# A change to a kernel

A Trainium2 kernel in raw Bass. Each change is traced through the code before it is run; then its result is given, and at the end why.

## The inputs

From the reference program:

~~~python
kernel_name = 'mk_prb_d1_jaxref_r4_38bd3c'
_drawn_inputs = setup_inputs
def setup_inputs(seed: int=0):
    np.random.seed(seed)
    _w = jnp.asarray
    def _L0_attn_setup():
        import jax, jax.numpy as jnp
        import numpy as np
        K_FACTOR = 0.5
        key = jax.random.key(seed)
        k1, k2, k3, k4 = jax.random.split(key, 4)
        B, S, H, I = (1, 512, 1024, 2752)
        x = jax.random.normal(k1, (B, S, H), dtype=jnp.float32)
        w_gate = jax.random.normal(k2, (I, H), dtype=jnp.float32) * 0.02
        w_up = jax.random.normal(k3, (I, H), dtype=jnp.float32) * 0.02
        w_down = jax.random.normal(k4, (H, I), dtype=jnp.float32) * 0.02
        return {'x': x, 'w_gate': w_gate, 'w_up': w_up, 'w_down': w_down}
    _L0_attn_in = _L0_attn_setup()
    def _L0_ffn_setup():
        import jax, jax.numpy as jnp
        import numpy as np
        HID, INT, LAT, NE, K = (1024, 2048, 512, 8, 2)
        LN_EPS = 1e-05
        def _layernorm(x, gamma, beta):
            mu = jnp.mean(x, axis=-1, keepdims=True)
            var = jnp.var(x, axis=-1, keepdims=True)
            return (x - mu) * jax.lax.rsqrt(var + LN_EPS) * gamma + beta
        key = jax.random.key(seed)
        ks = jax.random.split(key, 8)
        s = lambda d: 1.0 / np.sqrt(d)
        return {'hidden_states': jax.random.normal(ks[0], (4, 512, HID), jnp.float32), 'gate_w': jax.random.normal(ks[1], (HID, NE), jnp.float32) * s(HID), 'up_w': jax.random.normal(ks[2], (HID, INT), jnp.float32) * s(HID), 'down_w': jax.random.normal(ks[3], (INT, HID), jnp.float32) * s(INT), 'fc1_w': jax.random.normal(ks[4], (HID, LAT), jnp.float32) * s(HID), 'fc2_w': jax.random.normal(ks[5], (LAT, HID), jnp.float32) * s(LAT), 'expert_w': jax.random.normal(ks[6], (LAT, LAT), jnp.float32), 'ln_gamma': jnp.ones((HID,), jnp.float32), 'ln_beta': jnp.zeros((HID,), jnp.float32)}
    _L0_ffn_in = _L0_ffn_setup()
    _d = {'L0_attn_x': _L0_attn_in['x'], 'L0_attn_w_gate': _L0_attn_in['w_gate'], 'L0_attn_w_up': _L0_attn_in['w_up'], 'L0_attn_w_down': _L0_attn_in['w_down'], 'L0_ffn_gate_w': _L0_ffn_in['gate_w'], 'L0_ffn_up_w': _L0_ffn_in['up_w'], 'L0_ffn_down_w': _L0_ffn_in['down_w'], 'L0_ffn_fc1_w': _L0_ffn_in['fc1_w'], 'L0_ffn_fc2_w': _L0_ffn_in['fc2_w'], 'L0_ffn_expert_w': _L0_ffn_in['expert_w'], 'L0_ffn_ln_gamma': _L0_ffn_in['ln_gamma'], 'L0_ffn_ln_beta': _L0_ffn_in['ln_beta']}
    _x0 = _d['L0_attn_x']
    _d['L0_attn_x'] = jax.random.normal(jax.random.fold_in(jax.random.key(seed), 1), (4, 512, 1024), dtype=_x0.dtype)
    del _x0
    return _d
def setup_inputs(seed=0):
    import zlib
    import numpy as np
    out = dict(_drawn_inputs(seed))
    spreads = {'L0_ffn_ln_gamma': (1.0, 0.2), 'L0_ffn_ln_beta': (0.0, 0.1)}
    factors = {}
    for name, (base, spread) in spreads.items():
        noise = np.random.default_rng([zlib.crc32(name.encode()), seed]).standard_normal(out[name].shape)
        drawn = base * np.exp(spread * noise) if base else spread * noise
        out[name] = jnp.asarray(drawn.astype(out[name].dtype))
    for name, factor in factors.items():
        out[name] = (out[name] * factor).astype(out[name].dtype)
    return out
~~~

## The kernel

This version passes the check below. Parts that the changes do not touch are left out, as marked.

~~~python
from contextlib import ExitStack
import numpy as np
import concourse.bass as bass
from concourse import mybir
F32 = mybir.dt.float32
F32R = mybir.dt.float32r
I32 = mybir.dt.int32
U8 = mybir.dt.uint8
BF16 = mybir.dt.bfloat16
I16 = mybir.dt.int16
ALU = mybir.AluOpType
ACT = mybir.ActivationFunctionType
AX = mybir.AxisListType
P = 128
N = 512
TOKENS, HID = 2048, 1024
GATED, SHARED, LATENT, EXPERTS = 2752, 2048, 512, 8
KEPT = GATED - GATED // 2
EPS = 1e-5
TILES = N // P
BLOCKS = TOKENS // N
HK = HID // P
LK = LATENT // P
GK = -(-GATED // P)
LAST = GATED - (GK - 1) * P
PAD = P - LAST
GC = -(-GATED // N)
TAIL = GATED - (GC - 1) * N
SC = SHARED // N
RING = 4
BITS = 31
STEPS = [(("gate", c), HK) for c in range(GC)]
STEPS += [(("latent", 0), HK), (("hidden", 0), HK), (("hidden", 1), HK),
          (("routed", 0), LK), (("routed", 1), LK), (("shared", 0), HK), (("shared", 1), HK),
          (("hidden", 2), HK), (("hidden", 3), HK), (("up", GC - 2), HK), (("shared", 2), HK), (("shared", 3), HK)]
STEPS += [(("up", c), HK) for c in range(GC - 2)]
STEPS += [(("out", 0), GK), (("out", 1), GK)]
GROUPS = [GC - 2, GC - 1, *range(GC - 2)]
CHUNKS = [c for g in GROUPS for c in range(4 * g, min(4 * g + 4, GK))]
START, END, SET = {}, {}, {}
_m = 0
for _s, (_name, _n) in enumerate(STEPS):
    START[_name], END[_name], SET[_name] = _m, _m + _n - 1, _s % 2
    _m += _n
GRANULES = _m
ENDS = sorted(END.values())
INNER = GRANULES - len(STEPS)
TURN_AFTER = [5, 9, 13, 17]
AHEAD = 4
TURN_LEAD = 5
FILLED, USE = {}, {}
USES = [0] * 8
def _fill(key, bank):
    FILLED[key] = len(FILLED)
    USE[key] = (bank, USES[bank])
    USES[bank] += 1
for _name, _n in STEPS[:-2]:
    if _name == STEPS[-3][0]:
        for _c in range(AHEAD):
            _fill(("turn", 0, _c), _c)
    for _t in range(TILES):
        _fill((*_name, _t), 4 * SET[_name] + _t)
for _k in range(GK):
    if _k + AHEAD < GK:
        _fill(("turn", 0, _k + AHEAD), 4 + (_k + AHEAD) % 4)
for _t in range(TILES):
    _fill(("out", 0, _t), _t)
for _t in range(TILES):
    for _h in range(2):
        _fill(("token", _t, _h), 2 * (_t % 2) + _h)
for _t in range(TILES):
    _fill(("out", 1, _t), 4 + _t)
FILLS = len(FILLED)
FIRST = [("token", 0), ("token", 1), ("weights", 0), ("token", 2), ("token", 3), ("weights", 1)]
FIRST_AT, _m = {}, 0
for _key in FIRST:
    FIRST_AT[_key] = _m
    _m += 2 if _key[0] == "token" else LK
FIRST_FILLS = _m
FIRST_USES = [2, 2, 2, 2, 2, 2, 2, 2]
def filled(b, key):
    return FIRST_FILLS + b * FILLS + FILLED[key] + 1
def emptied(b, key):
    bank, use = USE[key]
    return bank, 1 + FIRST_USES[bank] + b * USES[bank] + use + 1
def released(b, m):
    return RING + b * INNER + sum(1 for x in range(m + 1) if x not in ENDS)
UP0, OUT0, OUT1 = START[("up", 0)], START[("out", 0)], START[("out", 1)]
HIGH_FROM = {"latent": 0, "hidden": LK, "turn": LK + SC * TILES, "token": LK + SC * TILES + GK}
HIGHS = LK + SC * TILES + GK + 2 * TILES
def highs(b, kind, n):
    return 2 * TILES + b * HIGHS + HIGH_FROM[kind] + n
READ_AT = {END[name] + RING: name for name, _ in STEPS if name[0] in ("gate", "latent", "routed", "shared")}
READ_UP_AT = {END[("up", g)] + (1 if g == GROUPS[-1] else RING): ("up", g) for g in range(GC - 1)}
SEARCH_AT = {END[("gate", GC - 1)] + RING + 1: 0}
while len(SEARCH_AT) < BITS:
    _last = max(SEARCH_AT)
    SEARCH_AT[_last + (3 if len(SEARCH_AT) % 4 else 4)] = len(SEARCH_AT)
SEARCH_FROM, SEARCH_END = min(SEARCH_AT), max(SEARCH_AT) + 3
MASK_AT = {max(SEARCH_END + 1 + i, END[("up", g)] + RING + 1 if g < GC - 1 else 0): g
           for i, g in enumerate(GROUPS[:-1])}
MASK_AT[OUT0 + 3] = GROUPS[-1]
GATED_AT = {OUT0 - TURN_LEAD + c: c for c in range(GK)}
TURNED_AT = {OUT0 - TURN_LEAD + 3 + c: c for c in range(AHEAD)}
TURNED_AT.update({OUT0 + c: c for c in range(AHEAD, GK)})
assert len(GATED_AT) == GK and len(MASK_AT) == GC
READ_HIDDEN_AT = {END[("hidden", i)] + RING: ("hidden", i) for i in range(SC)}
HIDDEN_AT = {END[("hidden", i)] + RING + t: (i, t) for i in range(SC) for t in range(TILES)}
GPSIMD_HI = [m for m in range(SEARCH_FROM, OUT0) if m % 3 == 1]
NORM_AT = [OUT0 + 2 + 3 * t for t in range(TILES)]
TOKENS_AT = [OUT0 + 18, OUT0 + 20, OUT1 + 10, OUT1 + 14]
RESIDUAL_LOAD = [UP0 + 2, UP0 + 3, NORM_AT[0] + 3, NORM_AT[1] + 3]
TOKENS_LOAD = [OUT0 + 14, OUT0 + 15, OUT1 + 7, OUT1 + 11]
VECTOR_TILES = (0, 1)
SCALAR_TILES = tuple(t for t in range(TILES) if t not in VECTOR_TILES)
NV, NS = len(VECTOR_TILES), len(SCALAR_TILES)
def scalar_his(b, m):
    return b * (GRANULES - len(GPSIMD_HI)) + sum(1 for x in range(m + 1) if x not in GPSIMD_HI)
def ring_slot_free(eng, raw_loaded, granule_used, bank_filled, b, m):
    eng.wait_ge(raw_loaded[m % RING], 16 * (b * (GRANULES // RING) + m // RING + 1))
    before = m - RING
    if before == -1:
        eng.wait_ge(bank_filled, FIRST_FILLS + b * FILLS)
    elif before < 0:
        eng.wait_ge(granule_used, b * INNER + RING + before + 2)
    elif before in ENDS:
        name = next(s for s in END if END[s] == before)
        eng.wait_ge(bank_filled, filled(b, (*name, TILES - 1)))
    else:
        eng.wait_ge(granule_used, released(b, before))
def searched(k):
    return 1 + k * (3 + NV)
SEARCHES = searched(BITS) + TILES + 4
def program(nc, x, w_gate, w_up, w_down, up_w, down_w, fc1_w, expert_w, fc2_w, gamma, beta, routed_w, y):
    ctx = ExitStack()
    with ctx:
        def sb(name, shape, dt):
            return ctx.enter_context(nc.sbuf_tensor(name, shape, dt))
        def over(name, shape, dt, offset):
            return nc.alloc_sbuf_tensor_at(name, shape, dt, offset=offset)
        def sem(name):
            return ctx.enter_context(nc.semaphore(name))
        size = GK * TILES * P * 4
        acc_at = -(-nc.sbuf_base // 32) * 32
        a_at = acc_at + TILES * HID * 4
        u_at = a_at + size
        rows_at = u_at + size
        sb("regions", [P, (TILES * HID * 4 + 2 * size + 2 * HID * 4) // 4], F32)
        acc = over("acc", [P, TILES, HID], F32, acc_at)
        rows = over("rows", [P, 2, HID], F32, rows_at)
        mag = over("mag", [P, GK, TILES, P], F32, a_at)
        prod = over("prod", [P, GK, TILES, P], F32, u_at)
        prod_t = [over("prod_t0", [P, GK, N], F32R, a_at), over("prod_t1", [P, GK, N], F32R, u_at)]
        hidden = [over(f"hidden{i}", [P, HK, N], F32R, u_at + i * HK * N * 4) for i in range(2)]
        squares = over("squares", [P, HK, N], F32, u_at + HK * N * 4)
        latent = [over("latent0", [P, LK, N], F32R, u_at + 2 * HK * N * 4), over("latent1", [P, LK, N], F32R, rows_at)]
        assert 2 * HK * N + LK * N <= (GK - 2) * TILES * P
        expert_raw = over("expert_raw", [P, LK, N], F32, a_at)
        fc2_raw = over("fc2_raw", [P, LK, HID], F32, a_at + LK * N * 4)
        expert = [over(f"expert{i}", [P, LK, N], F32R, a_at + (3 + i) * LK * N * 4) for i in range(2)]
        fc2 = [over(f"fc2_{i}", [P, LK, HID], F32R, u_at + i * LK * HID * 4) for i in range(2)]
        tok = [sb(f"tok{i}", [P, HK, N], F32R) for i in range(2)]
        raw = sb("raw", [P, RING, N], F32)
        w = [sb(f"w{i}", [P, RING, N], F32R) for i in range(2)]
        positive = sb("positive", [P, GK, TILES, P], U8)
        gamma_all = sb("gamma_all", [P, HID], F32)
        beta_all = sb("beta_all", [P, HID], F32)
        ident = sb("ident", [P, P], F32)
        junk_v = sb("junk_v", [P, GK, P], U8)
        junk_s = sb("junk_s", [P, GK, P], BF16)
        thr = sb("thr", [P, TILES], F32)
        cand = sb("cand", [P, TILES], F32)
        cnt = sb("cnt", [P, TILES], F32)
        step = sb("step", [P, TILES], F32)
        taken = sb("taken", [P, TILES], I32)
        extra = sb("extra", [P, TILES], F32)
        most = sb("most", [P, 32], F32)
        most_t = sb("most_t", [P, 32], F32)
        ties = sb("ties", [P, 1], I32)
        neg = sb("neg", [P, TILES], F32)
        top = sb("top", [P, TILES, 8], F32)
        route = sb("route", [P, TILES], F32)
        stats = sb("stats", [P, TILES, 2, 6], F32)
        mv = sb("mv", [P, TILES, 2], F32)
        var = sb("var", [P, TILES], F32)
        std = sb("std", [P, TILES], F32)
        rstd = sb("rstd", [P, TILES], F32)
        banks = [ctx.enter_context(nc.psum_tensor(f"bank{i}", [P, N], F32)) for i in range(8)]
        raw_loaded = [sem(f"raw_loaded{i}") for i in range(RING)]
        rows_loaded = [sem(f"rows_loaded{i}") for i in range(2)]
        consts_loaded = sem("consts_loaded")
        ident_ready = sem("ident_ready")
        hi_ready = sem("hi_ready")
        lo_ready = sem("lo_ready")
        granule_used = sem("granule_used")
        bank_filled = sem("bank_filled")
        bank_emptied = [sem(f"bank_emptied{i}") for i in range(8)]
        operand_hi = sem("operand_hi")
        hidden_lo = sem("hidden_lo")
        silu_done = sem("silu_done")
        signs_done = sem("signs_done")
        mag_ready = sem("mag_ready")
        route_ready = sem("route_ready")
        search = sem("search")
# ... lines 205 to 221 left out
        def source(m):
            name = max((s for s in START if START[s] <= m), key=lambda s: START[s])
            (kind, i), k = name, m - START[name]
            if kind in ("gate", "up"):
                width = N if i < GC - 1 else TAIL + EXPERTS + TAIL
                src = w_gate if kind == "gate" else w_up
                return src[k * P:(k + 1) * P, i * N:i * N + width], P, width
            if kind == "latent":
# ... lines 230 to 237 left out
            k = CHUNKS[k]
            n = P if k < GK - 1 else LAST
            return w_down[k * P:k * P + n, i * N:(i + 1) * N], n, N
        def rows_of(t):
            return rows[:, t % 2, :]
        block = ctx.enter_context(nc.Block())
        @block.sync
        def _(sp):
            def load_granule(m):
                src, n, width = source(m % GRANULES)
                if m == START[("routed", 0)]:
                    sp.wait_ge(routed_stored, 16)
                sp.dma_start(raw[0:n, m % RING, 0:width], src).then_inc(raw_loaded[m % RING], 16)
            def load_rows(b, t):
                sp.dma_start(rows_of(t), x[bass.ds(((b % BLOCKS) * TILES + t) * P, P), :])\
                  .then_inc(rows_loaded[t % 2], 16)
# ... lines 254 to 267 left out
            with sp.Fori(0, BLOCKS) as b:
                for m in range(GRANULES):
                    sp.wait_ge(lo_ready, b * GRANULES + m + 1)
                    load_granule(m + RING)
                    for t in range(TILES):
                        if m == RESIDUAL_LOAD[t]:
                            if t < 2:
                                sp.wait_ge(bank_filled, filled(b, ("routed", 1, TILES - 1)))
                            else:
                                sp.wait_ge(apply_step, b * 4 * TILES + 4 * (t - 1))
                            load_rows(b, t)
                        if m == TOKENS_LOAD[t]:
                            if t < 2:
                                sp.wait_ge(apply_step, b * 4 * TILES + 4 * (t + 3))
                            else:
                                sp.wait_ge(bank_filled, filled(b, ("token", t - 2, 1)))
                            load_rows(b + 1, t)
# ... lines 285 to 294 left out
        def _(pool):
# ... lines 296 to 299 left out
            for k in range(LK):
# ... lines 301 to 304 left out
                for h in range(2):
                    s = slice(h * N, (h + 1) * N)
                    pool.tensor_tensor(fc2[1][:, k, s], fc2_raw[:, k, s], fc2[0][:, k, s],
                                       ALU.subtract).then_inc(first_lo, 1)
            with pool.Fori(0, BLOCKS) as b:
                for m in range(GRANULES):
                    _, n, width = source(m)
                    r = m % RING
                    words, hi, lo = (v[0:n, r, 0:width] for v in (raw, *w))
                    if m in GPSIMD_HI:
                        ring_slot_free(pool, raw_loaded, granule_used, bank_filled, b, m)
                        pool.sem_inc(gpsimd_turn, 1)
                        pool.tensor_scalar(hi, words, 1.0, 1.0, ALU.mult, ALU.mult).then_inc(gpsimd_hi, 1)
                        pool.wait_ge(gpsimd_hi, b * len(GPSIMD_HI) + GPSIMD_HI.index(m) + 1)
                    else:
                        pool.wait_ge(hi_ready, scalar_his(b, m))
                    pool.tensor_tensor(lo, words, hi, ALU.subtract).then_inc(lo_ready, 1)
                    if m in HIDDEN_AT:
                        i, t = HIDDEN_AT[m]
# ... lines 324 to 327 left out
                    if m in GATED_AT:
                        c = CHUNKS[GATED_AT[m]]
                        pool.wait_ge(masked, (b * GC + GROUPS.index(c // 4) + 1) * TILES)
                        pool.tensor_tensor(prod[:, c, :, :], prod[:, c, :, :], mag[:, c, :, :],
                                           ALU.mult).then_inc(prod_ready, 1)
        @block.scalar
        def _(act):
            def split(b, m):
                _, n, width = source(m)
                r = m % RING
                ring_slot_free(act, raw_loaded, granule_used, bank_filled, b, m)
                act.activation(w[0][0:n, r, 0:width], raw[0:n, r, 0:width], ACT.Copy).then_inc(hi_ready, 1)
            def standard(e, t):
                act.wait_ge(norm_step, 5 * e + 5)
                act.activation(std[:, t:t + 1], var[:, t:t + 1], ACT.Sqrt).then_inc(std_ready, 1)
            def count(b, k, n, t):
                act.wait_ge(search, b * SEARCHES + searched(k) + 1)
                if k or n:
                    act.wait_ge(counted, (b * BITS + k) * NS + n)
                act.activation(junk_s[:, :, :], mag[:, :, t, :], ACT.Sign, scale=-1.0,
                               bias=cand[:, t:t + 1], accum_out=cnt[:, t:t + 1]).then_inc(counted, 1)
            def turn_tokens(t, fills):
                for h in range(2):
                    act.wait_ge(bank_filled, fills[h])
                    half = HK // 2
                    act.activation(tok[0][:, h * half:(h + 1) * half, t * P:(t + 1) * P],
                                   banks[2 * (t % 2) + h][:, :].rearrange("p (k n) -> p k n", n=P),
                                   ACT.Copy).then_inc(operand_hi, 1)
            def read_step(b, name):
                kind, i = name
                if kind == "routed" and i == 0:
                    act.wait_ge(stored, 16 * (b * TILES + 1))
                    act.wait_ge(route_ready, (b + 1) * (TILES + 1))
                for t in range(TILES):
                    bank = USE[(*name, t)][0]
                    if kind == "gate":
                        act.wait_ge(bank_filled, filled(b, (*name, t)))
                        if i < GC - 1:
                            act.activation(mag[:, 4 * i:4 * i + 4, t, :],
                                           banks[bank][:, :].rearrange("p (k n) -> p k n", n=P),
                                           ACT.Silu).then_inc(bank_emptied[bank], 1)
                        else:
                            act.activation(mag[:, GK - 2, t, :], banks[bank][:, 0:P], ACT.Silu).then_inc(silu_done, 1)
                            act.activation(mag[:, GK - 1, t, 0:LAST], banks[bank][:, P:P + LAST],
                                           ACT.Silu).then_inc(silu_done, 1)
                    if kind == "latent":
                        act.wait_ge(bank_filled, filled(b, (*name, t)))
                        act.activation(latent[0][:, t, :], banks[bank][:, :], ACT.Copy).then_inc(operand_hi, 1)
                    if kind == "hidden":
                        act.wait_ge(bank_filled, filled(b, (*name, t)))
                        act.activation(squares[:, i % 2 * TILES + t, :], banks[bank][:, :],
                                       ACT.Relu).then_inc(bank_emptied[bank], 1)
                    if kind == "routed":
                        act.wait_ge(bank_filled, filled(b, (*name, t)))
                        act.activation(acc[:, t, i * N:(i + 1) * N], banks[bank][:, :], ACT.Copy,
                                       scale=route[:, t:t + 1]).then_inc(bank_emptied[bank], 1)
            def square_hidden(b, i, t):
                bank, value = emptied(b, ("hidden", i, t))
                n = i % 2 * TILES + t
                act.wait_ge(bank_emptied[bank], value)
                act.activation(hidden[0][:, n, :], squares[:, n, :], ACT.Square).then_inc(operand_hi, 1)
            act.sem_inc(stored, 16)
            def first_parts(k):
                act.wait_ge(first_loaded, 32)
                act.activation(expert[0][:, k, :], expert_raw[:, k, :], ACT.Copy).then_inc(first_hi, 1)
                act.activation(fc2[0][:, k, :], fc2_raw[:, k, :], ACT.Copy).then_inc(first_hi, 1)
            def first_copy(h):
                for t in range(LK):
                    act.wait_ge(bank_filled, FIRST_AT[("weights", h)] + t + 1)
                    act.activation(acc[:, t, h * N:(h + 1) * N], banks[4 + t][:, :], ACT.Copy).then_inc(bank_emptied[4 + t], 1)
            def first_tokens(t):
                turn_tokens(t, [FIRST_AT[("token", t)] + 1, FIRST_AT[("token", t)] + 2])
# ... lines 400 to 413 left out
            with act.Fori(0, BLOCKS) as b:
                for m in range(GRANULES):
                    if m not in GPSIMD_HI:
                        split(b, m)
                    for at in (READ_AT, READ_HIDDEN_AT):
                        if m in at:
                            read_step(b, at[m])
                    if m in HIDDEN_AT:
                        square_hidden(b, *HIDDEN_AT[m])
                    for n, t in enumerate(SCALAR_TILES):
                        if m - n in SEARCH_AT:
                            count(b, SEARCH_AT[m - n], n, t)
                    for t in range(TILES):
                        if m == NORM_AT[t]:
# ... lines 428 to 432 left out
                    if m in TURNED_AT:
                        i = TURNED_AT[m]
                        c, bank = CHUNKS[i], USE[("turn", 0, i)][0]
                        n = P if c < GK - 1 else LAST
                        act.wait_ge(bank_filled, filled(b, ("turn", 0, i)))
                        act.activation(prod_t[0][0:n, c, :], banks[bank][0:n, :], ACT.Copy).then_inc(operand_hi, 1)
        @block.tensor
        def _(pe):
            def product(out, left, right, first, last):
                pe.matmul(out, left[0], right[0], start=first, stop=False)
                pe.matmul(out, left[0], right[1], start=False, stop=False)
                return pe.matmul(out, left[1], right[0], start=False, stop=last)
            def wait_bank(b, key):
                bank, value = emptied(b, key)
                pe.wait_ge(bank_emptied[bank], value - 1)
            def turn_token(t):
                for h in range(2):
                    for k in range(HK // 2):
                        last = pe.transpose(banks[2 * (t % 2) + h][:, k * P:(k + 1) * P],
                                            rows_of(t)[:, (h * HK // 2 + k) * P:(h * HK // 2 + k + 1) * P], ident[:, :])
                    last.then_inc(bank_filled, 1)
            def turn_product(b, i):
                c, bank = CHUNKS[i], USE[("turn", 0, i)][0]
                wait_bank(b, ("turn", 0, i))
                pe.wait_ge(prod_ready, b * GK + i + 1)
                for t in range(TILES):
                    last = pe.transpose(banks[bank][:, t * P:(t + 1) * P], prod[:, c, t, :], ident[:, :])
                last.then_inc(bank_filled, 1)
            def granule(b, name, k, count):
# ... lines 462 to 478 left out
                for t in range(TILES):
                    if k == 0:
                        wait_bank(b, (*name, t))
                    out = banks[USE[(*name, t)][0]]
                    s = slice(t * P, (t + 1) * P)
                    if kind in ("gate", "up"):
                        last = product(out[:, 0:width], [p[:, k, s] for p in tok], right, k == 0, k == count - 1)
                    elif kind in ("latent", "hidden"):
                        last = product(out[:, :], [p[:, r, s] for p in w], [p[:, k, :] for p in tok],
                                       k == 0, k == count - 1)
                    else:
                        left = {"routed": latent, "shared": hidden, "out": prod_t}[kind]
                        c = CHUNKS[k] if kind == "out" else k
                        last = product(out[:, :], [p[0:n, c, s] for p in left], right, k == 0, k == count - 1)
                    if k == count - 1:
# ... lines 494 to 500 left out
            for kind, i in FIRST:
                if kind == "token":
# ... lines 503 to 506 left out
                    turn_token(i)
                else:
                    for k in range(LK):
                        pe.wait_ge(first_lo, 3 * k + 2 + i)
# ... lines 511 to 517 left out
            with pe.Fori(0, BLOCKS) as b:
                for name, count in STEPS:
                    for k in range(count):
                        granule(b, name, k, count)
                        if 0 <= START[name] + k - (OUT0 - TURN_LEAD) < AHEAD:
                            turn_product(b, START[name] + k - (OUT0 - TURN_LEAD))
                        if name == ("out", 0) and k + AHEAD < GK:
                            turn_product(b, k + AHEAD)
# ... lines 526 to 532 left out
        def _(dve):
            def moments(e, t, src):
                dve.wait_ge(norm_step, 5 * e + 1)
                for h in range(2):
                    dve.bn_stats(stats[:, t, h, :], src[:, h * N:(h + 1) * N]).then_inc(norm_step, 1)
                dve.drain()
                dve.bn_aggr(mv[:, t, :], stats[:, t, :, :]).then_inc(norm_step, 1)
                dve.wait_ge(norm_step, 5 * e + 4)
                dve.tensor_scalar(var[:, t:t + 1], mv[:, t, 1:2], EPS, None, ALU.add).then_inc(norm_step, 1)
            def inverse(e, t):
                dve.wait_ge(std_ready, e + 1)
                dve.reciprocal(rstd[:, t:t + 1], std[:, t:t + 1]).then_inc(norm_step, 1)
                dve.wait_ge(norm_step, 5 * e + 6)
            def normalise(e, t, loads):
                dve.wait_ge(rows_loaded[t % 2], 16 * loads)
                moments(e, t, rows_of(t))
                inverse(e, t)
                dve.tensor_scalar(rows_of(t), rows_of(t), mv[:, t, 0:1], rstd[:, t:t + 1], ALU.subtract,
                                  ALU.mult).then_inc(tokens_ready, 1)
            def turn_tokens(t, highs):
                for h in range(2):
                    half = HK // 2
                    bank = 2 * (t % 2) + h
                    s = slice(t * P, (t + 1) * P)
                    dve.wait_ge(operand_hi, highs + h + 1)
                    dve.tensor_tensor(tok[1][:, h * half:(h + 1) * half, s],
                                      banks[bank][:, :].rearrange("p (k n) -> p k n", n=P),
                                      tok[0][:, h * half:(h + 1) * half, s], ALU.subtract).then_inc(bank_emptied[bank], 1)
            def read_gate(b, c):
                if c < GC - 1:
                    for t in range(TILES):
                        bank, value = emptied(b, ("gate", c, t))
                        dve.wait_ge(bank_emptied[bank], value)
                    parts = [(slice(4 * c, 4 * c + 4), slice(0, P))]
                else:
                    dve.wait_ge(silu_done, (b + 1) * 2 * TILES)
                    parts = [(GK - 2, slice(0, P)), (GK - 1, slice(0, LAST))]
                for i, (ks, ns) in enumerate(parts):
                    dve.tensor_scalar(positive[:, ks, :, ns], mag[:, ks, :, ns], 0.0, 2.0, ALU.is_ge,
                                      ALU.mult).then_inc(signs_done, 1)
                    dve.wait_ge(signs_done, b * (GC + 1) + c + i + 1)
                    bits = mag[:, ks, :, ns].bitcast(I32)
                    dve.tensor_scalar(bits, bits, 0x7FFFFFFF, None, ALU.bitwise_and).then_inc(mag_ready, 1)
            def read_logits(b):
                for t in range(TILES):
                    bank = USE[("gate", GC - 1, t)][0]
                    dve.max(top[:, t, :], banks[bank][:, TAIL:TAIL + EXPERTS]).then_inc(route_ready, 1)
                dve.wait_ge(route_ready, b * (TILES + 1) + TILES)
                dve.tensor_tensor(route[:, :], top[:, :, 0], top[:, :, 1], ALU.add).then_inc(route_ready, 1)
            def read_step(b, name):
                kind, i = name
                if kind == "gate":
                    read_gate(b, i)
                    if i == GC - 1:
                        read_logits(b)
                        dve.memset(mag[:, GK - 1, :, LAST:P], -1.0).then_inc(mag_ready, 1)
                        dve.memset(prod[:, GK - 1, :, LAST:P], 0.0).then_inc(mag_ready, 1)
                        for t in range(TILES):
                            bank = USE[("gate", GC - 1, t)][0]
                            for ks, ns, first in ((GK - 2, slice(0, P), TAIL + EXPERTS),
                                                  (GK - 1, slice(0, LAST), TAIL + EXPERTS + P)):
                                ins = dve.scalar_tensor_tensor(
                                    out=prod[:, ks, t, ns], in0=positive[:, ks, t, ns], scalar=-1.0,
                                    in1=banks[bank][:, first:first + ns.stop], op0=ALU.add, op1=ALU.mult)
                                ins.then_inc(bank_emptied[bank] if ks == GK - 1 else kept, 1)
                for t in range(TILES):
                    key = (*name, t)
                    bank, value = USE[key][0], emptied(b, key)[1]
                    cols = slice(i % 2 * N, (i % 2 + 1) * N)
                    if kind == "latent":
                        dve.wait_ge(operand_hi, highs(b, kind, t + 1))
                        dve.tensor_tensor(latent[1][:, t, :], banks[bank][:, :], latent[0][:, t, :],
                                          ALU.subtract).then_inc(bank_emptied[bank], 1)
                    if kind == "shared":
                        dve.wait_ge(bank_filled, filled(b, key))
                        over_bank, over_value = emptied(b, ("routed" if i < 2 else "shared", i % 2, t))
                        dve.wait_ge(bank_emptied[over_bank], over_value)
                        dve.tensor_tensor(acc[:, t, cols], banks[bank][:, :], acc[:, t, cols],
                                          ALU.add).then_inc(bank_emptied[bank], 1)
                    if kind == "up":
                        dve.wait_ge(bank_filled, filled(b, key))
                        dve.scalar_tensor_tensor(out=prod[:, 4 * i:4 * i + 4, t, :],
                                                 in0=positive[:, 4 * i:4 * i + 4, t, :], scalar=-1.0,
                                                 in1=banks[bank][:, :].rearrange("p (k n) -> p k n", n=P),
                                                 op0=ALU.add, op1=ALU.mult).then_inc(bank_emptied[bank], 1)
            def settle(b, k):
                at = b * SEARCHES + searched(k) + 1 + NV
                dve.wait_ge(counted, (b * BITS + k + 1) * NS)
                dve.wait_ge(search, at)
                dve.scalar_tensor_tensor(out=step[:, :], in0=cnt[:, :], scalar=float(PAD + 1), in1=cand[:, :],
                                         op0=ALU.is_le, op1=ALU.mult).then_inc(search, 1)
                dve.wait_ge(search, at + 1)
                dve.tensor_tensor(thr[:, :], thr[:, :], step[:, :], ALU.max).then_inc(search, 1)
                dve.wait_ge(search, at + 2)
            def search_bit(b, k):
                at = b * SEARCHES + searched(k)
                dve.wait_ge(search, at)
                dve.tensor_scalar(cand[:, :].bitcast(I32), thr[:, :].bitcast(I32), 1 << (BITS - 1 - k), None,
                                  ALU.bitwise_or).then_inc(search, 1)
                for i, t in enumerate(VECTOR_TILES):
                    dve.wait_ge(search, at + 1 + i)
                    dve.tensor_scalar(junk_v[:, :, :], mag[:, :, t, :], cand[:, t:t + 1], float(1 - (GATED - KEPT)),
                                      ALU.is_lt, ALU.add, accum_out=cnt[:, t:t + 1]).then_inc(search, 1)
            def drop_ties(b):
                at = b * SEARCHES + searched(BITS)
                for t in range(TILES):
                    dve.wait_ge(search, at + t)
                    dve.tensor_scalar(junk_v[:, :, :], mag[:, :, t, :], thr[:, t:t + 1], None, ALU.is_ge, ALU.add,
                                      accum_out=cnt[:, t:t + 1]).then_inc(search, 1)
                dve.wait_ge(search, at + TILES)
                dve.tensor_scalar(extra[:, :], cnt[:, :], -float(KEPT), None, ALU.add).then_inc(search, 1)
                dve.wait_ge(search, at + TILES + 1)
                dve.tensor_reduce(most[:, 0:1], extra[:, :], AX.X, ALU.max).then_inc(search, 1)
                dve.wait_ge(search, at + TILES + 2)
                dve.transpose(most_t[:, :], most[:, :]).then_inc(search, 1)
                dve.wait_ge(search, at + TILES + 3)
                dve.tensor_reduce(ties[:, :], most_t[:, :], AX.X, ALU.max).then_inc(search, 1)
                dve.drain()
                excess = sum(dve.value_load(ties[q:q + 1, 0:1], min_val=0, max_val=GATED) for q in range(0, P, 32))
                with dve.If(excess > 0):
                    dve.scalar_tensor_tensor(out=cand[:, :], in0=thr[:, :], scalar=0.7 * 2.0 ** -23, in1=thr[:, :],
                                             op0=ALU.mult, op1=ALU.add)
                    for t in range(TILES):
                        dve.drain()
                        dve.tensor_scalar(junk_v[:, :, :], mag[:, :, t, :], cand[:, t:t + 1], None, ALU.is_ge,
                                          ALU.add, accum_out=cnt[:, t:t + 1])
                    dve.drain()
                    dve.tensor_scalar(taken[:, :], cnt[:, :], float(KEPT), None, ALU.is_ge)
                    dve.tensor_scalar(neg[:, :], cnt[:, :], -float(KEPT), None, ALU.add)
                    dve.drain()
                    dve.copy_predicated(thr[:, :], taken[:, :], cand[:, :])
                    dve.copy_predicated(extra[:, :], taken[:, :], neg[:, :])
                    dve.drain()
                    dve.tensor_scalar(neg[:, :], thr[:, :], -1.0, None, ALU.mult)
                    equal = junk_v[:, :, :].rearrange("p k n -> p (k n)")
                    rank = junk_s[:, :, :].bitcast(I16).rearrange("p k n -> p (k n)")
                    for t in range(TILES):
                        dve.drain()
                        dve.tensor_scalar(junk_v[:, :, :], mag[:, :, t, :], thr[:, t:t + 1], None, ALU.is_equal)
                        dve.drain()
                        dve.tensor_tensor_scan(rank, equal, equal, 0.0, ALU.add, ALU.max)
                        dve.drain()
                        dve.scalar_tensor_tensor(out=equal, in0=rank, scalar=extra[:, t:t + 1], in1=equal,
                                                 op0=ALU.is_le, op1=ALU.mult)
                        dve.drain()
                        dve.scalar_tensor_tensor(out=mag[:, :, t, :], in0=junk_v[:, :, :], scalar=neg[:, t:t + 1],
                                                 in1=mag[:, :, t, :], op0=ALU.mult, op1=ALU.add)
                    dve.drain()
            def mask(b, g):
                ks = slice(4 * g, min(4 * g + 4, GK))
                for t in range(TILES):
                    bank, value = emptied(b, ("up", g, t) if g < GC - 1 else ("gate", g, t))
                    dve.wait_ge(bank_emptied[bank], value)
                    if g == GC - 1:
                        dve.wait_ge(kept, (b + 1) * TILES)
                    dve.scalar_tensor_tensor(out=prod[:, ks, t, :], in0=mag[:, ks, t, :], scalar=thr[:, t:t + 1],
                                             in1=prod[:, ks, t, :], op0=ALU.is_ge, op1=ALU.mult)\
                       .then_inc(masked, 1)
            def add_out(b, i):
                for t in range(TILES):
                    bank = USE[("out", i, t)][0]
                    dve.wait_ge(bank_filled, filled(b, ("out", i, t)))
                    dve.wait_ge(apply_step, (b * TILES + t + 1) * 4)
                    dve.tensor_tensor(acc[:, t, i * N:(i + 1) * N], banks[bank][:, :], acc[:, t, i * N:(i + 1) * N],
                                      ALU.add).then_inc(bank_emptied[bank], 1)
            def apply_norm(b, t):
                at = (b * TILES + t) * 4
                dve.tensor_scalar(acc[:, t, :], acc[:, t, :], mv[:, t, 0:1], rstd[:, t:t + 1], ALU.subtract,
                                  ALU.mult).then_inc(apply_step, 1)
                dve.wait_ge(apply_step, at + 1)
                dve.tensor_tensor(acc[:, t, :], acc[:, t, :], gamma_all[:, :], ALU.mult).then_inc(apply_step, 1)
                dve.wait_ge(apply_step, at + 2)
                dve.tensor_tensor(acc[:, t, :], acc[:, t, :], beta_all[:, :], ALU.add).then_inc(apply_step, 1)
                dve.wait_ge(apply_step, at + 3)
                dve.wait_ge(rows_loaded[t % 2], 16 * (2 + 4 * b + t // 2 + 1))
                dve.tensor_tensor(acc[:, t, :], acc[:, t, :], rows_of(t), ALU.add).then_inc(apply_step, 1)
            dve.sem_inc(norm_step, 1)
            dve.sem_inc(hidden_lo, 1)
            dve.memset(most[:, :], 0.0).then_inc(constants_set, 1)
            dve.wait_ge(constants_set, 1)
            normalise(0, 0, 1)
            for t in range(1, TILES):
                normalise(t, t, t // 2 + 1)
                turn_tokens(t - 1, 2 * (t - 1))
            turn_tokens(TILES - 1, 2 * (TILES - 1))
            dve.wait_ge(consts_loaded, 32)
            with dve.Fori(0, BLOCKS) as b:
                for m in range(GRANULES):
                    if m in READ_AT:
                        read_step(b, READ_AT[m])
                    if m - 1 in HIDDEN_AT:
                        i, t = HIDDEN_AT[m - 1]
                        n = i % 2 * TILES + t
                        dve.wait_ge(squared, b * SC * TILES + i * TILES + t + 1)
                        dve.tensor_tensor(hidden[1][:, n, :], squares[:, n, :], hidden[0][:, n, :],
                                          ALU.subtract).then_inc(hidden_lo, 1)
                    if m in READ_UP_AT:
                        read_step(b, READ_UP_AT[m])
                    if m == SEARCH_FROM:
                        dve.wait_ge(mag_ready, (b + 1) * (GC + 3))
                        dve.memset(thr[:, :], 0.0).then_inc(search, 1)
                    if m in SEARCH_AT:
                        if SEARCH_AT[m]:
                            settle(b, SEARCH_AT[m] - 1)
                        search_bit(b, SEARCH_AT[m])
                    if m == SEARCH_END:
                        settle(b, BITS - 1)
                        drop_ties(b)
                    if m in MASK_AT:
                        mask(b, MASK_AT[m])
                    for t in range(TILES):
                        if m == NORM_AT[t]:
                            for i in (2, 3):
                                bank, value = emptied(b, ("shared", i, t))
                                dve.wait_ge(bank_emptied[bank], value)
                            moments(TILES + 8 * b + t, t, acc[:, t, :])
                        if m == NORM_AT[t] + 2:
                            inverse(TILES + 8 * b + t, t)
                            apply_norm(b, t)
                        if m == TOKENS_AT[t]:
                            normalise(TILES + 8 * b + TILES + t, t, 2 + 4 * b + 2 + t // 2 + 1)
                        if m == OUT1 + TURN_AFTER[t] + RING:
                            turn_tokens(t, highs(b, "token", 2 * t))
                    if m in TURNED_AT:
                        i = TURNED_AT[m]
                        c, bank = CHUNKS[i], USE[("turn", 0, i)][0]
                        n = P if c < GK - 1 else LAST
                        dve.wait_ge(operand_hi, highs(b, "turn", i + 1))
                        dve.tensor_tensor(prod_t[1][0:n, c, :], banks[bank][0:n, :], prod_t[0][0:n, c, :],
                                          ALU.subtract).then_inc(bank_emptied[bank], 1)
# ... lines 763 to 765 left out
def kernel(**inputs):
# ... lines 767 to 769 left out
    arrays = {
        "x": np.ascontiguousarray(a["L0_attn_x"].reshape(TOKENS, HID)),
        "w_gate": np.ascontiguousarray(np.concatenate(
            [a["L0_attn_w_gate"].T, a["L0_ffn_gate_w"], a["L0_attn_w_up"][GATED - TAIL:].T], axis=1)),
        "w_up": np.ascontiguousarray(a["L0_attn_w_up"][:GATED - TAIL].T),
        "w_down": np.ascontiguousarray(a["L0_attn_w_down"].T),
        "up_w": a["L0_ffn_up_w"], "down_w": a["L0_ffn_down_w"], "fc1_w": a["L0_ffn_fc1_w"],
# ... lines 777 to 780 left out
    args = [nc.dram_tensor(f"{k}_dram", v.shape, F32, kind="ExternalInput").ap() for k, v in arrays.items()]
    y = nc.dram_tensor("y_dram", (TOKENS, HID), F32, kind="ExternalOutput").ap()
    routed_w = nc.dram_tensor("routed_w", (LATENT, HID), F32, kind="Internal").ap()
# ... lines 784 to 787 left out
~~~

## The check

Each version is built for the chip and then run in the instruction-level simulator with its race detector on. The run must end, and the outputs must be finite and agree with the reference within bounds. A version can fail by a data race, a semaphore race, a deadlock, NaN or inf, wrong values, a read of memory that it has not written, or a refusal by the build. The simulator fills memory that was never written with NaN and refuses most reads of bytes that still belong to an earlier tile.

## Change 1, to the kernel above

~~~diff
--- before.py
+++ after.py
@@ -29,6 +29,7 @@
 SC = SHARED // N
 RING = 4
 BITS = 31
+TOP_BITS = 15
 STEPS = [(("gate", c), HK) for c in range(GC)]
 STEPS += [(("latent", 0), HK), (("hidden", 0), HK), (("hidden", 1), HK),
           (("routed", 0), LK), (("routed", 1), LK), (("shared", 0), HK), (("shared", 1), HK),
@@ -92,10 +93,13 @@
     return 2 * TILES + b * HIGHS + HIGH_FROM[kind] + n
 READ_AT = {END[name] + RING: name for name, _ in STEPS if name[0] in ("gate", "latent", "routed", "shared")}
 READ_UP_AT = {END[("up", g)] + (1 if g == GROUPS[-1] else RING): ("up", g) for g in range(GC - 1)}
+NV = TILES // 2
+NS = TILES - NV
+VECTOR_TILES, SCALAR_TILES = range(NV), range(NV, TILES)
 SEARCH_AT = {END[("gate", GC - 1)] + RING + 1: 0}
 while len(SEARCH_AT) < BITS:
     _last = max(SEARCH_AT)
-    SEARCH_AT[_last + (3 if len(SEARCH_AT) % 4 else 4)] = len(SEARCH_AT)
+    SEARCH_AT[_last + (2 if len(SEARCH_AT) < TOP_BITS else 3) + len(SEARCH_AT) % 2] = len(SEARCH_AT)
 SEARCH_FROM, SEARCH_END = min(SEARCH_AT), max(SEARCH_AT) + 3
 MASK_AT = {max(SEARCH_END + 1 + i, END[("up", g)] + RING + 1 if g < GC - 1 else 0): g
            for i, g in enumerate(GROUPS[:-1])}
@@ -106,14 +110,11 @@
 assert len(GATED_AT) == GK and len(MASK_AT) == GC
 READ_HIDDEN_AT = {END[("hidden", i)] + RING: ("hidden", i) for i in range(SC)}
 HIDDEN_AT = {END[("hidden", i)] + RING + t: (i, t) for i in range(SC) for t in range(TILES)}
-GPSIMD_HI = [m for m in range(SEARCH_FROM, OUT0) if m % 3 == 1]
+GPSIMD_HI = [m for m in range(SEARCH_FROM, OUT0) if m % 2 == 1]
 NORM_AT = [OUT0 + 2 + 3 * t for t in range(TILES)]
 TOKENS_AT = [OUT0 + 18, OUT0 + 20, OUT1 + 10, OUT1 + 14]
 RESIDUAL_LOAD = [UP0 + 2, UP0 + 3, NORM_AT[0] + 3, NORM_AT[1] + 3]
 TOKENS_LOAD = [OUT0 + 14, OUT0 + 15, OUT1 + 7, OUT1 + 11]
-VECTOR_TILES = (0, 1)
-SCALAR_TILES = tuple(t for t in range(TILES) if t not in VECTOR_TILES)
-NV, NS = len(VECTOR_TILES), len(SCALAR_TILES)
 def scalar_his(b, m):
     return b * (GRANULES - len(GPSIMD_HI)) + sum(1 for x in range(m + 1) if x not in GPSIMD_HI)
 def ring_slot_free(eng, raw_loaded, granule_used, bank_filled, b, m):
@@ -128,6 +129,7 @@
         eng.wait_ge(bank_filled, filled(b, (*name, TILES - 1)))
     else:
         eng.wait_ge(granule_used, released(b, before))
+MAG_STEPS = 2 * (GC - 1) + 5
 def searched(k):
     return 1 + k * (3 + NV)
 SEARCHES = searched(BITS) + TILES + 4
@@ -166,8 +168,9 @@
         gamma_all = sb("gamma_all", [P, HID], F32)
         beta_all = sb("beta_all", [P, HID], F32)
         ident = sb("ident", [P, P], F32)
-        junk_v = sb("junk_v", [P, GK, P], U8)
-        junk_s = sb("junk_s", [P, GK, P], BF16)
+        mag_top = sb("mag_top", [P, GK, NV, P], BF16)
+        junk_v = sb("junk_v", [P, GK, P], BF16)
+        junk_s = sb("junk_s", [P, GK, P], U8)
         thr = sb("thr", [P, TILES], F32)
         cand = sb("cand", [P, TILES], F32)
         cnt = sb("cnt", [P, TILES], F32)
@@ -573,6 +576,13 @@
                     dve.wait_ge(signs_done, b * (GC + 1) + c + i + 1)
                     bits = mag[:, ks, :, ns].bitcast(I32)
                     dve.tensor_scalar(bits, bits, 0x7FFFFFFF, None, ALU.bitwise_and).then_inc(mag_ready, 1)
+                if c < GC - 1:
+                    top_halves(b, 4 * c, 2 * c + 1)
+            def top_halves(b, k, steps):
+                ks = slice(k, min(k + 4, GK))
+                dve.wait_ge(mag_ready, b * MAG_STEPS + steps)
+                halves = mag[:, ks, 0:NV, :].bitcast(BF16).rearrange("p k t (n h) -> p k t n h", h=2)
+                dve.tensor_copy(mag_top[:, ks, :, :], halves[:, :, :, :, 1]).then_inc(mag_ready, 1)
             def read_logits(b):
                 for t in range(TILES):
                     bank = USE[("gate", GC - 1, t)][0]
@@ -587,6 +597,7 @@
                         read_logits(b)
                         dve.memset(mag[:, GK - 1, :, LAST:P], -1.0).then_inc(mag_ready, 1)
                         dve.memset(prod[:, GK - 1, :, LAST:P], 0.0).then_inc(mag_ready, 1)
+                        top_halves(b, 4 * i, 2 * i + 4)
                         for t in range(TILES):
                             bank = USE[("gate", GC - 1, t)][0]
                             for ks, ns, first in ((GK - 2, slice(0, P), TAIL + EXPERTS),
@@ -631,7 +642,8 @@
                                   ALU.bitwise_or).then_inc(search, 1)
                 for i, t in enumerate(VECTOR_TILES):
                     dve.wait_ge(search, at + 1 + i)
-                    dve.tensor_scalar(junk_v[:, :, :], mag[:, :, t, :], cand[:, t:t + 1], float(1 - (GATED - KEPT)),
+                    words = mag_top[:, :, t, :] if k < TOP_BITS else mag[:, :, t, :]
+                    dve.tensor_scalar(junk_v[:, :, :], words, cand[:, t:t + 1], float(1 - (GATED - KEPT)),
                                       ALU.is_lt, ALU.add, accum_out=cnt[:, t:t + 1]).then_inc(search, 1)
             def drop_ties(b):
                 at = b * SEARCHES + searched(BITS)
@@ -664,18 +676,18 @@
                     dve.copy_predicated(extra[:, :], taken[:, :], neg[:, :])
                     dve.drain()
                     dve.tensor_scalar(neg[:, :], thr[:, :], -1.0, None, ALU.mult)
-                    equal = junk_v[:, :, :].rearrange("p k n -> p (k n)")
-                    rank = junk_s[:, :, :].bitcast(I16).rearrange("p k n -> p (k n)")
+                    equal = junk_s[:, :, :].rearrange("p k n -> p (k n)")
+                    rank = junk_v[:, :, :].bitcast(I16).rearrange("p k n -> p (k n)")
                     for t in range(TILES):
                         dve.drain()
-                        dve.tensor_scalar(junk_v[:, :, :], mag[:, :, t, :], thr[:, t:t + 1], None, ALU.is_equal)
+                        dve.tensor_scalar(junk_s[:, :, :], mag[:, :, t, :], thr[:, t:t + 1], None, ALU.is_equal)
                         dve.drain()
                         dve.tensor_tensor_scan(rank, equal, equal, 0.0, ALU.add, ALU.max)
                         dve.drain()
                         dve.scalar_tensor_tensor(out=equal, in0=rank, scalar=extra[:, t:t + 1], in1=equal,
                                                  op0=ALU.is_le, op1=ALU.mult)
                         dve.drain()
-                        dve.scalar_tensor_tensor(out=mag[:, :, t, :], in0=junk_v[:, :, :], scalar=neg[:, t:t + 1],
+                        dve.scalar_tensor_tensor(out=mag[:, :, t, :], in0=junk_s[:, :, :], scalar=neg[:, t:t + 1],
                                                  in1=mag[:, :, t, :], op0=ALU.mult, op1=ALU.add)
                     dve.drain()
             def mask(b, g):
@@ -729,7 +741,7 @@
                     if m in READ_UP_AT:
                         read_step(b, READ_UP_AT[m])
                     if m == SEARCH_FROM:
-                        dve.wait_ge(mag_ready, (b + 1) * (GC + 3))
+                        dve.wait_ge(mag_ready, (b + 1) * MAG_STEPS)
                         dve.memset(thr[:, :], 0.0).then_inc(search, 1)
                     if m in SEARCH_AT:
                         if SEARCH_AT[m]:
~~~

### Trace

1. Hunks in order.
- `TOP_BITS = 15`: new constant.
- `NV`, `NS`, `VECTOR_TILES`, `SCALAR_TILES` move up (values 2, 2, tiles 0-1, tiles 2-3); `SEARCH_AT` spacing changes, moving `SEARCH_END` and `MASK_AT`.
- `GPSIMD_HI`: every odd m instead of `m % 3 == 1`; touches `hi_ready`, `gpsimd_hi`, `gpsimd_turn`, ring slots of `w[0]`.
- `MAG_STEPS = 2 * (GC - 1) + 5`.
- New `mag_top` [128, 22, 2, 128] bf16; `junk_v` becomes bf16, `junk_s` u8.
- `top_halves`: VectorE copy from `mag` into `mag_top`, counted on `mag_ready`.
- A call `top_halves(b, 4 * i, 2 * i + 4)` after the two memsets.
- `search_bit` reads `mag_top` for k < 15.
- `drop_ties` swaps `junk_v` and `junk_s`.
- The wait at `SEARCH_FROM` becomes `(b + 1) * MAG_STEPS`.

2. Constants. GK = 22, LAST = 64, PAD = 64, GC = 6, TAIL = 192. Gate steps end at 47. START of ("up", 0) is 136, OUT0 = 168, OUT1 = 190, GRANULES = 212. MAG_STEPS = 15.

3. Does SBUF still fit? Bytes per partition before the change: regions 16384 + 2·45056 + 8192 = 114688; `tok` 32768; `raw` 8192; `w` 16384; `positive` 11264; `gamma_all` and `beta_all` 8192; `ident` 512; junk 2816 + 5632 = 8448; small tiles 16·7 (thr, cand, cnt, step, taken, extra, neg) + 256 + 4 + 128 + 16 + 192 + 32 + 48 = 788. The sum is 201236. The swap of junk dtypes keeps 8448. `mag_top` adds 22·2·128·2 = 11264, giving 212500. The Trainium skill, page "SBUF — State Buffer", gives 224 KiB active less 16 KiB of descriptor scratch, which is about 208 KiB, or about 212,800 bytes. The margin is about 300 bytes. Rounding each small tile up to 32 bytes makes 960 in place of 788, so 212672, still 320 below the limit. The lines left out before `source` sit among semaphore declarations and are not counted. On the printed lines the space fits, narrowly.

4. Does `mag_ready` count right? Block 0: c = 0 gives the and (1), `top_halves` waits for 2·0 + 1 = 1, copy (2). c = 2: and (5), wait 5, copy (6). c = 4: and (9), wait 9, copy (10). c = 5: two ands (11, 12), two memsets (13, 14), wait 2·5 + 4 = 14, copy (15). That is MAG_STEPS, and the wait at `SEARCH_FROM` for 15 covers the last copy. Block 3 adds 45 throughout, ending at 60. All increments come from VectorE, and each wait equals the number issued up to that point, so only those increments can meet it.

5. Is every byte of `mag_top` written before the first read? Chunks 0-19 come from c = 0..4, and `slice(20, 22)` from the last call. In chunk 21 columns 0:64 come from the Silu and the and, columns 64:128 from `dve.memset(mag[:, GK - 1, :, LAST:P], -1.0)`, which count 14 covers. The first reader is `search_bit` at m = 52, behind the wait for 15. The next block's first copy follows that block's bit searches, each closed by `dve.wait_ge(search, at)` in `settle`.

6. Is the copy legal and exact? The source is [128, 4, 2, 128] bf16 with steps 1024, 256, 2 and offset one element: three free dims, start at 2 bytes past a word, which the same SBUF page reports as measured correct for bf16 VectorE reads. Index 1 is the upper half, that is sign, exponent and seven mantissa bits. The pad −1.0 is 0xBF800000, upper half 0xBF80, exactly −1.0. Only finite upper halves are addressed.

7. Does the truncated compare give the same count? Bit k is `1 << (30 - k)`; k = 14 is bit 16, so for k < 15 `cand` has its low 16 bits zero. For non-negative patterns, mag < cand holds exactly when the truncated mag < cand. At k = 15 (bit 15) the code reads `mag` again. The pad stays below any `cand`. The outputs are 0/1 plus a constant route through `accum_out`; `cnt` is F32, and VectorE computes in fp32 internally, so counts up to 2816 stay exact with `junk_v` in bf16.

8. `junk_s` as u8 in `count`. `act.activation(junk_s, mag, ACT.Sign, scale=-1.0, bias=cand, accum_out=cnt)` gives −1, 0 or 1. Does the u8 store spoil `cnt`? The Trainium skill, page "ScalarE activation tables: per-element evaluation and per-set limits", states that the accumulator adds the fp32 results. The stored bytes are never read as counts: `drop_ties` overwrites all of `junk_s` with `is_equal` before the scan. Whether a −1 written to u8 draws a complaint, the Trainium skill does not say; this remains an open risk.

9. Sharing of junk in `drop_ties`. VectorE writes `junk_s` after `settle(b, 30)` waited `counted >= (b * BITS + 31) * NS`, so ScalarE's last Sign is complete. ScalarE's next-block write waits on `search` past the next block's first `cand`, which follows the final `dve.drain()`. `rank` is `junk_v` bitcast to I16, 2816 elements, matching `equal` in u8, 2816 elements.

10. New schedule. Search starts at 52. Steps for len 1..14 are 3, 2 alternately, 35 in total, so bit 14 is at 87. Len 15..30 are 4, 3 alternately, 56 in total, so bit 30 is at 143 and SEARCH_END = 146 (before: 149, 152). MASK_AT: g = 4 at 147, g = 5 at 148, g = 0 at max(149, 148) = 149, g = 1 at 156, g = 2 at 164, g = 3 at 171; six keys, the assert holds. READ_UP_AT is 123, 147, 155, 163, 168, each before its mask; at m = 147 the read of ("up", 0) and the mask of group 4 touch chunks 0-3 and 16-19. The smallest gap is 2, so `count` at m and m + 1 still finishes its slots before the next `settle` at m + 2, and `counted` keeps its order.

11. `GPSIMD_HI` is 53, 55, ..., 167, 58 entries. Ring slots 1 and 3 of `w[0]` are then written by GpSimd, slots 0 and 2 by ScalarE. `scalar_his` and the `gpsimd_hi` wait derive from the list: at m = 54, `scalar_his(0, 54)` = 54, matching ScalarE's splits 0-52 and 54. Both writers call `ring_slot_free` first. At m = 169 ScalarE retakes slot 1 after that same call for granule 165. TensorE's waits on the ring lie in left-out lines of `granule`.

12. Can the earlier search close a cycle? `count` at ScalarE step m waits on VectorE's `search_bit` at step m; `settle` at m + 2 or later waits on ScalarE step m + 1. Splits at step m need TensorE only past granule m − 4. Bank reads on VectorE sit at END + 4; for example ("shared", 0) is read at 91 = 87 + 4, ahead of the search in that step, and TensorE needs those banks at granule 96. The waits followed in this step point to an equal or earlier step, so a cycle is not likely.

13. Weighing. No fault follows from the printed lines. The riskiest new access is the last copy into `mag_top`, which reads the memset pad of chunk 21; `dve.wait_ge(mag_ready, b * MAG_STEPS + steps)` with steps = 14 closes it. Remaining risks in order: a build refusal for space, then the u8 output of Sign. The forecast is a pass.

Verdict before the run: it passes the check (chance of passing: 70 in 100).

### Result

The version passed the check.

## Why change 1 passed

A near version read memory that it had not written, or went out of bounds:

~~~text
RuntimeError: Attempt to read data for sbuf tensor mag_halves_52 (id: 10) accessed memory that's potentially conflicting with
  - mag_51 (line 142, 
~~~

From that version to this one:

~~~diff
--- before.py
+++ after.py
@@ -152,5 +152,4 @@
         rows = over("rows", [P, 2, HID], F32, rows_at)
         mag = over("mag", [P, GK, TILES, P], F32, a_at)
-        mag_halves = over("mag_halves", [P, GK, TILES, P, 2], BF16, a_at)
         prod = over("prod", [P, GK, TILES, P], F32, u_at)
         prod_t = [over("prod_t0", [P, GK, N], F32R, a_at), over("prod_t1", [P, GK, N], F32R, u_at)]
@@ -583,5 +582,6 @@
                 ks = slice(k, min(k + 4, GK))
                 dve.wait_ge(mag_ready, b * MAG_STEPS + steps)
-                dve.tensor_copy(mag_top[:, ks, :, :], mag_halves[:, ks, 0:NV, :, 1]).then_inc(mag_ready, 1)
+                halves = mag[:, ks, 0:NV, :].bitcast(BF16).rearrange("p k t (n h) -> p k t n h", h=2)
+                dve.tensor_copy(mag_top[:, ks, :, :], halves[:, :, :, :, 1]).then_inc(mag_ready, 1)
             def read_logits(b):
                 for t in range(TILES):
~~~

The change needs the upper 16 bits of the fp32 words of tiles 0 and 1 in `mag`, and how those bytes are named is where it could most easily have broken. `top_halves` reads them through `mag[:, ks, 0:NV, :].bitcast(BF16).rearrange(...)`, so the reader uses the same tensor that the Silu activations, the `bitwise_and` and the `memset` wrote.

The near version declared a second tensor, `over("mag_halves", [P, GK, TILES, P, 2], BF16, a_at)`, on the same bytes and read from it. No instruction writes under that name, so the bytes still belonged to `mag`, and the message names that pair: `mag_halves_52` conflicting with `mag_51`. The rule is the one the check states, and the message fits it: most reads of bytes that still belong to another tensor are refused. The passing kernel also lays `prod_t0` over `a_at`, but ScalarE writes `prod_t[0]` under that name before TensorE reads it.

Ordering is the same in both versions: `dve.wait_ge(mag_ready, b * MAG_STEPS + steps)` waits for 1, 3, 5, 7, 9 and 14 in block 0, each covering the writes copied. Both forms address the same bytes, so the near version would likely give the same values on a chip (not run).

The trace in hindsight. The forecast was right, but steps 3 and 12 contain an error. Step 3 miscounts the rounding: the small tiles rounded up to 32 bytes make 992 bytes, not 960, so the total is 212704 and about 130 bytes remain, not 320; the space still fits. Step 12 puts VectorE's bank reads at END + 4, but `READ_UP_AT` reads ("up", 3) at END + 1 = 168. Steps 4 to 6 hold: the `mag_ready` counts reach 15 per block, and the copy is ordered behind the pad `memset`. The trace never stated that the `bitcast` keeps the read under the name `mag`, which is what the near version's message turns on. The pass settles two doubts for the build and simulator: the space of step 3 (212500 bytes against about 212,800) and the u8 output of Sign in step 8; the latter on a chip is not run. Steps 3, 11 and 12 rested partly on left-out lines, including TensorE's waits in `granule`.

To carry over. When a change reads existing SBUF bytes as another dtype, check under which tensor name they were last written: a `bitcast` of that tensor keeps the name, while most reads through a second tensor placed at the same offset and never written are refused by the simulator.
